# A change to a kernel

A Trainium2 kernel in raw Bass for eight cores. Each change is traced through the code before it is run; then its result is given, and at the end why.

## The inputs

From the reference program:

~~~python
kernel_name = 'mk_recurrent_d1_jaxref_2048_cbf732'
def setup_inputs(seed: int = 0):
    np.random.seed(seed)
    _w = jnp.asarray
    def _L0_attn_setup():
        import jax, jax.numpy as jnp
        import numpy as np
        D_MODEL = 2048
        NHEAD = 16
        LN_EPS = 1e-05
        key = jax.random.key(seed)
        ks = jax.random.split(key, 6)
        scale = 1.0 / np.sqrt(D_MODEL)
        return {'x': jax.random.normal(ks[0], (4, 4096, D_MODEL), dtype=jnp.float32), 'Wq': jax.random.normal(ks[1], (D_MODEL, D_MODEL), dtype=jnp.float32) * scale, 'Wv': jax.random.normal(ks[2], (D_MODEL, D_MODEL), dtype=jnp.float32) * scale, 'Wg': jax.random.normal(ks[3], (D_MODEL, D_MODEL), dtype=jnp.float32) * scale, 'Wo': jax.random.normal(ks[4], (D_MODEL, D_MODEL), dtype=jnp.float32) * scale, 'beta': jnp.full((NHEAD,), -0.2, dtype=jnp.float32), 'ln_g': jnp.ones((D_MODEL,), dtype=jnp.float32), 'ln_b': jnp.zeros((D_MODEL,), dtype=jnp.float32)}
    _L0_attn_in = _L0_attn_setup()
    def _L0_ffn_setup():
        import jax, jax.numpy as jnp
        import numpy as np
        DIM = 2048
        INNER = 4 * DIM
        EPS = 1e-05
        def simple_rms_norm(x):
            d = x.shape[-1]
            n = jnp.linalg.norm(x, axis=-1, keepdims=True)
            return x / jnp.maximum(n, 1e-12) * jnp.sqrt(jnp.asarray(d, x.dtype))
        def activation_quant(x):
            scale = 127.0 / jnp.clip(jnp.max(jnp.abs(x), axis=-1, keepdims=True), EPS)
            return jnp.clip(jnp.round(x * scale), -128, 127) / scale
        def weight_quant(w):
            scale = 1.0 / jnp.clip(jnp.mean(jnp.abs(w)), EPS)
            return jnp.clip(jnp.round(w * scale), -1, 1) / scale
        def ste(x, q):
            return x + jax.lax.stop_gradient(q - x)
        def bitlinear158(x, w):
            xn = simple_rms_norm(x)
            xq = ste(xn, activation_quant(xn))
            wq = ste(w, weight_quant(w))
            return jnp.einsum('bsi,oi->bso', xq, wq)
        key = jax.random.key(seed)
        k1, k2, k3 = jax.random.split(key, 3)
        x = jax.random.normal(k1, (4, 2048, DIM), dtype=jnp.float32)
        w1 = jax.random.normal(k2, (INNER, DIM), dtype=jnp.float32) * DIM ** (-0.5)
        w2 = jax.random.normal(k3, (DIM, INNER), dtype=jnp.float32) * INNER ** (-0.5)
        return {'x': x, 'w1': w1, 'w2': w2}
    _L0_ffn_in = _L0_ffn_setup()
    _d = {
        "L0_attn_x": _L0_attn_in["x"],
        "L0_attn_Wq": _L0_attn_in["Wq"],
        "L0_attn_Wv": _L0_attn_in["Wv"],
        "L0_attn_Wg": _L0_attn_in["Wg"],
        "L0_attn_Wo": _L0_attn_in["Wo"],
        "L0_attn_beta": _L0_attn_in["beta"],
        "L0_attn_ln_g": _L0_attn_in["ln_g"],
        "L0_attn_ln_b": _L0_attn_in["ln_b"],
        "L0_ffn_w1": _L0_ffn_in["w1"],
        "L0_ffn_w2": _L0_ffn_in["w2"],
    }
    _x0 = _d["L0_attn_x"]
    _d["L0_attn_x"] = jax.random.normal(jax.random.fold_in(jax.random.key(seed), 1), (2, 16384, 2048), dtype=_x0.dtype)
    del _x0
    return _d
~~~

## The kernel

This version passes the check below. Parts that the changes do not touch are left out, as marked.

~~~python
import numpy as np
import ml_dtypes
import concourse.bass as bass
import concourse.mybir as mybir
from concourse.bass_utils import run_bass_kernel_spmd
from contextlib import ExitStack
F32 = mybir.dt.float32
BF16 = mybir.dt.bfloat16
FP8 = mybir.dt.float8e4
I32 = mybir.dt.int32
AF = mybir.ActivationFunctionType
ALU = mybir.AluOpType
# ... lines 13 to 16 left out
TOK = 4096
# ... lines 18 to 21 left out
SQD = 45.254833995939045
# ... lines 23 to 29 stand in the diff
EARLY_AT = (0, 4, 10)
# ... lines 31 to 33 left out
        self.sem, self.n, self.table = sem, 0, table
    def up(self, *name, k=1):
        self.n += k
        if name:
            self.table[name] = self.n
        return k
    def mark(self, *name):
        self.table[name] = self.n
    def at(self, *name):
        return self.table.get(name, 1)
# ... lines 44 to 50 stand in the diff
    return [ABS_BASE[st] + g for g in share(ABS_SHARE[st], s)]
# ... lines 52 to 55 left out
    return [k for k in range(12, 25) if slot_step(k) == s]
# ... lines 57 to 62 stand in the diff
    return share(QUANT_SHARE[st], s)
def ring_attn(hf, st, c):
    return 64 * hf + 16 * st + c
# ... lines 66 to 83 left out
def quad_tile(qd, t):
    a, pz = divmod(qd, 2)
# ... lines 86 to 108 left out
def _program(nc, tables):
# ... lines 110 to 128 left out
    with ExitStack() as ctx:
        base = (nc.sbuf_base + 63) // 64 * 64
        spot = [0]
        def at(name, width, dtyp, off):
            return nc.alloc_sbuf_tensor_at(name, [128, width], dtyp, offset=base + off)
        OX, OY, ORING, OZ = 0, 65536, 131072, 147456
        OXT, OROW, OMACC, OBG, OQST, OP, OSM = 163840, 172032, 176128, 178176, 194560, 198656, 206848
        xn = at("xn", 32768, BF16, OX)
        y = at("y", 32768, BF16, OY)
        wr = [at(f"wr{i}", 2048, BF16, ORING + 4096 * i) for i in range(4)]
        sumy = at("sumy", 2048, F32, OZ)
        sumq = at("sumq", 2048, F32, OZ + 8192)
        xs = [at(f"xs{i}", 2048, F32, OZ + 8192 * i if i < 2 else OY + 8192 * (i - 2)) for i in range(4)]
        xt = [at(f"xt{i}", 512, F32, OXT + 2048 * i) for i in range(4)]
        xti = [at(f"xti{i}", 512, I32, OXT + 2048 * i) for i in range(4)]
        meanb = at("meanb", 512, F32, OROW)
        rsb = at("rsb", 512, F32, OROW + 2048)
        macc = [at("macc0", 512, F32, OMACC), at("macc1", 512, F32, OP + 4096)]
        bg = [at(f"bg{i}", 1024, F32, OBG + 4096 * i) for i in range(4)]
        bgi = [at(f"bgi{i}", 1024, I32, OBG + 4096 * i) for i in range(4)]
# ... lines 149 to 165 left out
        vt = [at(f"vt{i}", 512, F32, OX + 49152 + 2048 * i) for i in range(2)]
        sg = [at(f"sg{i}", 512, F32, OX + 53248 + 2048 * i) for i in range(2)]
        sin = [at(f"sin{i}", 512, BF16, OX + 57344 + 1024 * i) for i in range(4)]
# ... lines 169 to 175 left out
        sg4 = [at(f"sg4{i}", 512, F32, OX + 53248 + 2048 * i if i < 2 else OQST + 2048 * (i - 2)) for i in range(4)]
# ... lines 177 to 182 left out
        xres = [at(f"xres{i}", 512, F32, OP + 2048 * i) for i in range(4)]
# ... lines 184 to 218 left out
        BASE = [small(f"BASE{i}", 64, BF16) for i in range(2)]
        zsum = small("zsum", 8)
        cons = small("cons", 2)
        wcol = small("wcol", 8)
        fh = small("fh", 32)
        assert OSM + spot[0] <= 212800, spot[0]
        ps = [ctx.enter_context(nc.psum_tensor(f"ps{i}", [128, 512], F32)) for i in range(8)]
        def tally(name):
            return Tally(ctx.enter_context(nc.semaphore(name)), tables.setdefault(name, {}))
        T = tally("t_done")
        V = tally("v_done")
        S = tally("s_done")
# ... lines 231 to 234 left out
        P = tally("p_done")
        PF = [[tally(f"pref_loaded{h}{j}") for j in range(4)] for h in range(5)]
        BG = [tally(f"bg_loaded{i}") for i in range(4)]
# ... lines 238 to 241 left out
        XR = [tally(f"res_loaded{i}") for i in range(4)]
        SI = [tally(f"s_loaded{i}") for i in range(4)]
# ... lines 244 to 246 left out
        def xn_at(c, n):
            return xn[:, 2048 * c + 512 * n:2048 * c + 512 * n + 512]
        def y_at(c, n):
            return y[:, 2048 * c + 512 * n:2048 * c + 512 * n + 512]
        def tok(t, n):
            return t[:, 512 * n:512 * n + 512]
# ... lines 253 to 259 left out
        def unit(dram, blk, u):
            hi, th = QUADRANT[u // 4]
            oc = 8 * hi + 2 * (u % 4)
# ... lines 263 to 284 left out
        def sync(b):
            def load_x(n, m):
                i = 4 * n + m
                if n == 4 and m < 2:
                    b.wait_ge(V.sem, V.at("yg", 0, 63))
                elif i >= 4:
                    b.wait_ge(V.sem, V.at("xst", i - 4 if i < 6 else i - 2))
                r = 512 * n + 128 * m
                k = xs_at(i)
                b.dma_start(out=xs[k][:, :], in_=x_d[r:r + 128, :]).then_inc(XS[k].sem, XS[k].up("x", i, k=16))
# ... lines 295 to 309 stand in the diff
                if g < 4:
                    b.wait_ge(T.sem, T.at("pz", 22))
                elif g < 260:
# ... lines 313 to 315 left out
                b.dma_start(out=bg[g % 4][:, :], in_=bg_src(k)).then_inc(BG[g % 4].sem, BG[g % 4].up("bg", g, k=16))
# ... lines 317 to 337 left out
            for st in (GV, GG, GO):
                for s in range(64):
# ... lines 340 to 353 stand in the diff
                        load_pair(QUANT_BASE[st] + j)
                    if st == GO and s % 2 == 1:
# ... lines 356 to 359 left out
                b.wait_ge(T.sem, T.at("blk", r - 4))
# ... lines 361 to 393 left out
        def pool(b):
# ... lines 395 to 397 left out
                    b.wait_ge(T.sem, T.at("blk", r - 4))
                b.dma_start(out=wr[r % 4][:, :], in_=W_d[st][c]).then_inc(RG[r % 4].sem, RG[r % 4].up("w", r, k=16))
            def load_pref(g):
                old = home_before(g)
                if old >= 0:
                    b.wait_ge(T.sem, T.at("pz", old))
                elif PREF_HOME[g] == 4:
# ... lines 405 to 407 left out
                    b.dma_start(out=t[:, :], in_=xp_d[128 * i:128 * i + 128, :]).then_inc(sem.sem, sem.up("p", i, k=16))
# ... lines 409 to 415 stand in the diff
                if c == 0:
                    b.tensor_copy(tok(sumy, n), y_at(c, n)).then_inc(P.sem, P.up("sumy", hf, s))
                else:
                    b.wait_ge(P.sem, P.at("sumy", hf, s - 4))
                    b.tensor_tensor(tok(sumy, n), tok(sumy, n), y_at(c, n), ALU.add).then_inc(P.sem, P.up("sumy", hf, s))
# ... lines 421 to 424 left out
                    b.wait_ge(P.sem, P.at("sumq", hf, s - 4))
                b.tensor_tensor(tok(sumq, n), tok(sumq, n), sqt[s % 2][:, :], ALU.add).then_inc(P.sem, P.up("sumq", hf, s))
# ... lines 427 to 447 left out
            for k in range(16, 128):
                if k + 3 < 128:
                    load_w((k + 3) // 64, (k + 3) // 16 % 4, (k + 3) % 16)
                hf, st, c = k // 64, k // 16 % 4, k % 16
                if st == GV:
                    for s in range(4 * c, 4 * c + 4):
                        add_sum(hf, s)
# ... lines 455 to 460 stand in the diff
            for i in range(2):
                b.wait_ge(SS[i].sem, SS[i].at("s", 1, 14 + i))
            def load_xq(blk, c):
                i = 128 + 16 * blk + c
                b.wait_ge(V.sem, V.at("xqi", i - 4))
                b.wait_ge(S.sem, S.at("xq", i - 4))
                b.dma_start(out=xt[i % 4][:, :], in_=xT_d[blk, c]).then_inc(XP[i % 4].sem, XP[i % 4].up("xt", i, k=16))
# ... lines 468 to 478 left out
                        b.wait_ge(T.sem, T.at("up", 0, 63))
# ... lines 480 to 488 left out
            def load_units(blk, x):
                for j in range(4):
                    u = 4 * x + j
                    b.wait_ge(OS[j].sem, OS[j].n)
                    b.dma_start(out=two(xres[j][:, :]), in_=unit(xT_d, blk, u)).then_inc(XR[j].sem, XR[j].up("x", blk, u, k=16))
                    hi, th = QUADRANT[x]
                    oc, t0 = 8 * hi + 2 * j, 512 * (blk % 4) + 256 * th
                    b.dma_start(out=two(sin[j][:, :]), in_=s_d[blk // 4, oc:oc + 2, :, t0:t0 + 256].rearrange("o p t -> p o t")
# ... lines 497 to 508 stand in the diff
                b.dma_start(out=unit(out_d, blk, u), in_=two(xres[j][:, :])).then_inc(OS[j].sem, OS[j].up("o", blk, u, k=16))
# ... lines 510 to 518 left out
            for pz in range(4):
                for j in range(4):
                    oc = 4 * pz + j
                    if pz > 0:
                        b.wait_ge(OS[j].sem, OS[j].n)
                    b.dma_start(out=xres[j][:, :], in_=xT_d[0, oc]).then_inc(XR[j].sem, XR[j].up("x", 0, oc, k=16))
                    b.dma_start(out=sin[j][:, :], in_=s_d[0, oc, :, 0:512]).then_inc(SI[j].sem, SI[j].up("s", 0, oc, k=16))
                for qd in QUADS[pz]:
                    for i in range(5):
                        store_combo(qd, i)
# ... lines 529 to 535 stand in the diff
                    if blk == 1:
# ... lines 537 to 549 left out
        def vector(b):
            def own():
                b.wait_ge(V.sem, V.n)
# ... lines 553 to 555 left out
            def x_sub(n, m):
                i = 4 * n + m
                h = xs_at(i)
                b.wait_ge(XS[h].sem, XS[h].at("x", i))
                own()
                for k in range(4):
                    b.bn_stats(bst[:, 6 * k:6 * k + 6], xs[h][:, 512 * k:512 * k + 512]
                               ).then_inc(V.sem, V.up("xst", i))
                own()
                b.bn_aggr(mv[:, 2 * m:2 * m + 2], bst[:, :]).then_inc(V.sem, V.up())
                if m == 3:
                    own()
                    b.tensor_copy(MEAN[:, 4 * n:4 * n + 4], mv[:, 0:8:2]).then_inc(V.sem, V.up())
                    own()
                    b.tensor_copy(VAR[:, 4 * n:4 * n + 4], mv[:, 1:8:2]).then_inc(V.sem, V.up("xvar", n))
            def x_rows(n, banks):
                b.wait_ge(T.sem, T.at("bmean", n))
# ... lines 573 to 579 stand in the diff
            def x_max(n, c):
                i = 16 * n + c
# ... lines 582 to 587 stand in the diff
                    b.tensor_tensor(acc[:, :], acc[:, :], xsq[i % 2][:, :], ALU.max).then_inc(V.sem, V.up("xmax", i))
            def x_chunk(n, c):
                i = 16 * n + c
                t = xt[i % 4]
                b.wait_ge(XT[i % 4].sem, XT[i % 4].at("xt", i))
                own()
# ... lines 594 to 604 stand in the diff
                own()
                b.reciprocal(f[:, 16:24], f[:, 8:16]).then_inc(V.sem, V.up())
                own()
                b.scalar_tensor_tensor(f[:, 16:24], f[:, 0:8], 0.5, f[:, 16:24], ALU.mult, ALU.mult).then_inc(V.sem, V.up())
                own()
                b.scalar_tensor_tensor(f[:, 8:16], f[:, 8:16], 0.5, f[:, 16:24], ALU.mult, ALU.add).then_inc(V.sem, V.up())
            def x_final(n, bank):
                cc = slice(4 * n, 4 * n + 4)
                b.wait_ge(T.sem, T.at("mtr", n))
                own()
                b.reduce_max(fx[:, 0:4], ps[bank][:, :].rearrange("p (m f) -> p m f", m=4), AX.X
                             ).then_inc(V.sem, V.up("xmx", n))
                b.tensor_tensor(fx[:, 4:8], RS[:, cc], RS[:, cc], ALU.mult).then_inc(V.sem, V.up())
                own()
                b.scalar_tensor_tensor(fx[:, 4:8], VAR[:, cc], float(D), fx[:, 4:8], ALU.mult, ALU.mult
                                       ).then_inc(V.sem, V.up())
                own()
                b.tensor_scalar(fx[:, 0:8], fx[:, 0:8], 1e-34, None, ALU.max).then_inc(V.sem, V.up("xn2", n))
                b.wait_ge(S.sem, S.at("xnrm", n))
                refine(fx)
                own()
                b.tensor_scalar(fx[:, 12:16], fx[:, 12:16], 1e-12, None, ALU.max).then_inc(V.sem, V.up())
                own()
                b.reciprocal(fx[:, 16:20], fx[:, 12:16]).then_inc(V.sem, V.up())
                own()
                b.tensor_scalar(fx[:, 16:20], fx[:, 16:20], SQD, None, ALU.mult).then_inc(V.sem, V.up())
                own()
                b.tensor_tensor(fx[:, 20:24], fx[:, 8:12], RS[:, cc], ALU.mult).then_inc(V.sem, V.up())
                own()
                b.tensor_tensor(fx[:, 20:24], fx[:, 20:24], fx[:, 16:20], ALU.mult).then_inc(V.sem, V.up())
                own()
                b.tensor_scalar(fx[:, 20:24], fx[:, 20:24], 1e-5, None, ALU.max).then_inc(V.sem, V.up())
                own()
                b.reciprocal(fx[:, 0:4], fx[:, 20:24]).then_inc(V.sem, V.up())
                b.tensor_scalar(E1[:, cc], fx[:, 20:24], 1.0 / 127.0, None, ALU.mult).then_inc(V.sem, V.up())
                own()
                b.scalar_tensor_tensor(fx[:, 0:4], fx[:, 16:20], 127.0, fx[:, 0:4], ALU.mult, ALU.mult
                                       ).then_inc(V.sem, V.up())
                own()
                b.tensor_tensor(AQ[:, cc], fx[:, 0:4], RS[:, cc], ALU.mult).then_inc(V.sem, V.up("xfin", n))
# ... lines 645 to 697 left out
                b.wait_ge(X.sem, X.at("xt", i))
# ... lines 699 to 701 left out
                b.tensor_tensor(xti[i % 4][:, :], xt[i % 4][:, :], rsb[:, :], ALU.mult).then_inc(V.sem, V.up("xqi", i))
# ... lines 703 to 726 left out
            b.wait_ge(T.sem, T.at("pz", 23))
# ... lines 728 to 740 left out
# ... lines 741 to 753 stand in the diff
            def quant_share(st, s, n=64):
                for j in (quant_steps(st, s) if n == 64 else share(QUANT_SHARE[st], s, n)):
                    quant_pair(QUANT_BASE[st] + j)
            for hf in range(2):
                if hf == 1:
                    b.wait_ge(S.sem, S.at("abs", 255))
                    own()
                    b.reduce_sum(wcol[:, 0:1], absw[:, 0:128], AX.X).then_inc(V.sem, V.up())
                    b.reduce_sum(wcol[:, 1:2], absw[:, 128:256], AX.X).then_inc(V.sem, V.up("wtot"))
                    b.wait_ge(T.sem, T.at("wtot"))
                    own()
# ... lines 765 to 773 stand in the diff
                        quant_share(Q, s)
                for s, (c, n) in enumerate(steps(hf, GV)):
# ... lines 776 to 779 left out
                    b.wait_ge(T.sem, T.at("mm", hf, GV, s))
# ... lines 781 to 798 left out
                b.wait_ge(P.sem, P.at("sumq", hf, 63))
                for n in range(4):
                    own()
                    b.tensor_tensor(nrmt[n % 2][:, :], tok(sumy, n), tok(sumy, n), ALU.mult).then_inc(V.sem, V.up())
                    b.wait_ge(T.sem, T.at("ymsq", hf, n))
                    own()
                    b.scalar_tensor_tensor(tok(sumq, n), ps[4 + n][:, :], 1.0 / D, nrmt[n % 2][:, :],
# ... lines 806 to 812 stand in the diff
                    b.wait_ge(V.sem, V.at("nrm2", hf, s))
                    b.scalar_tensor_tensor(y_at(c1, n1), nrmt[s % 2][:, :], lnb[:, c1:c1 + 1], gate[s % 4][:, :],
                                           ALU.add, ALU.mult).then_inc(V.sem, V.up("yg", hf, s))
                for s, (c, n) in enumerate(steps(hf, GG)):
                    own()
                    b.tensor_tensor(nrmt[s % 2][:, :], y_at(c, n), tok(sumy, n), ALU.subtract
                                    ).then_inc(V.sem, V.up("nrm1", hf, s))
# ... lines 820 to 825 stand in the diff
                        quant_share(GG, s)
# ... lines 827 to 844 stand in the diff
# ... lines 845 to 847 left out
                        quant_share(GO, s)
# ... lines 849 to 852 left out
                b.wait_ge(T.sem, T.at("up", blk, ic))
# ... lines 854 to 859 left out
            def up_stats(blk, ic):
# ... lines 861 to 871 left out
                elif blk > 0:
                    b.tensor_tensor(hsum[p][:, :], hsum[p][:, :], hsq[i % 2][:, :], ALU.add
                                    ).then_inc(V.sem, V.up("acc", blk, ic))
# ... lines 875 to 900 stand in the diff
# ... lines 901 to 919 left out
            def t_ops(blk, p, k0, k1):
                (ha, ta, sign), (hb, tb) = (T_PAIR[p][0] + (T_PAIR[p][2],)), T_PAIR[p][1]
                for kc in range(k0, k1):
# ... lines 923 to 926 left out
                        b.wait_ge(T.sem, T.at("blk", ring_down(blk, 8 * p0 + 2 * a0 + 1)))
                    b.tensor_tensor(t_at(t), h_at(blk, 32 * ha + kc)[:, 256 * ta:256 * ta + 256],
                                    h_at(blk, 32 * hb + kc)[:, 256 * tb:256 * tb + 256],
                                    ALU.add if sign > 0 else ALU.subtract).then_inc(V.sem, V.up("t", blk, p, kc))
            def part(t, i):
                return t[:, 512 * i:512 * i + 512]
# ... lines 933 to 939 stand in the diff
                b.tensor_tensor(two(vt[u % 2][:, :]), two(vt[u % 2][:, :]), e2_half(QUADRANT[u // 4][1]), ALU.mult
# ... lines 941 to 1069 left out
        def scalar(b):
            def own():
                b.wait_ge(S.sem, S.n)
# ... lines 1073 to 1078 left out
            def x_rs(n):
                b.wait_ge(V.sem, V.at("xvar", n))
                own()
                b.activation(lnv[:, :], VAR[:, 4 * n:4 * n + 4], AF.Ln, bias=eps).then_inc(S.sem, S.up())
                own()
                b.activation(RS[:, 4 * n:4 * n + 4], lnv[:, :], AF.Exp, scale=-0.5).then_inc(S.sem, S.up("xrs", n))
            def x_nrm(n):
                b.wait_ge(V.sem, V.at("xn2", n))
                b.activation(fx[:, 8:16], fx[:, 0:8], AF.Sqrt).then_inc(S.sem, S.up("xnrm", n))
            def x_sq(n, c):
                i = 16 * n + c
                b.wait_ge(V.sem, V.at("xc", i))
                if i >= 2:
                    b.wait_ge(V.sem, V.at("xmax", i - 2))
                b.activation(xsq[i % 2][:, :], xt[i % 4][:, :], AF.Square).then_inc(S.sem, S.up("xsq", i))
# ... lines 1094 to 1108 left out
            def pref_base(g):
# ... lines 1110 to 1112 left out
                    b.wait_ge(T.sem, T.at("pz", g - 2))
                for jj in range(4):
                    b.activation(BASE[p][:, 16 * jj:16 * jj + 16], expc[p][:, 16 * jj:16 * jj + 16], AF.Exp,
                                 bias=pbias[p][:, jj:jj + 1]).then_inc(S.sem, S.up("base", g))
# ... lines 1117 to 1123 left out
            def evac(hf, st, s, c, n, bank):
                b.wait_ge(T.sem, T.at("mm", hf, st, s))
                if st == Q:
                    if hf == 1 and s == 0:
                        b.wait_ge(T.sem, T.at("mm", 0, GO, 63))
# ... lines 1129 to 1135 left out
                else:
# ... lines 1137 to 1140 left out
                    b.activation(sst[c % 2][:, 512 * n:512 * n + 512], ps[bank][:, :], AF.Copy
                                 ).then_inc(S.sem, S.up("ev", hf, st, s))
            def absmean(st, s):
                for g in abs_share(st, s):
# ... lines 1145 to 1150 stand in the diff
                for c in range(16):
                    x_sq(n, c)
# ... lines 1153 to 1184 left out
            def q_conv(blk, c):
                i = 128 + 16 * blk + c
                b.wait_ge(V.sem, V.at("xqi", i))
                if blk < 2 and c == 0:
                    b.wait_ge(T.sem, T.at("mm", 1, GG, 63))
                b.activation(xq[blk % 2][:, 512 * c:512 * c + 512], xti[i % 4][:, :], AF.Copy
                             ).then_inc(S.sem, S.up("xq", i))
# ... lines 1192 to 1200 stand in the diff
                        b.wait_ge(P.sem, P.at("sumq", hf, s - 2))
                    if hf == 1 and s < 2:
                        b.wait_ge(SS[1].sem, SS[1].at("s", 0, 15))
                    if c == 0:
                        b.activation(tok(sumq, n), y_at(c, n), AF.Square).then_inc(S.sem, S.up("ysq", hf, s))
                    else:
# ... lines 1207 to 1237 stand in the diff
                i = 64 * blk + ic
# ... lines 1239 to 1255 left out
                    square(blk, ic)
# ... lines 1257 to 1262 stand in the diff
                                q_conv(blk + 1, k)
# ... lines 1264 to 1271 left out
                for n in range(128 if blk else 64):
# ... lines 1273 to 1283 left out
                    else:
                        kc, th = half_of(n)
                        b.activation(h_at(blk, kc)[:, 256 * th:256 * th + 256], qh[n % 4][:, :], AF.Copy
# ... lines 1287 to 1289 left out
                for u in range(16):
# ... lines 1291 to 1303 stand in the diff
            b.wait_ge(V.sem, V.at("init"))
            def spread(bank, src, n):
                for m in range(4):
                    mm = b.matmul(ps[bank][:, 128 * m:128 * m + 128], wide(src[:, 4 * n + m:4 * n + m + 1]), ident[:, :],
                                  start=True, stop=True)
                return mm
            def x_rows(n, banks):
                b.wait_ge(S.sem, S.at("xrs", n))
                if n > 0:
                    b.wait_ge(V.sem, V.at("rsb", n - 1))
                spread(banks[0], MEAN, n).then_inc(T.sem, T.up("bmean", n))
                spread(banks[1], RS, n).then_inc(T.sem, T.up("brs", n))
            def x_maxes(n, bank):
                b.wait_ge(V.sem, V.at("xmax", 16 * n + 15))
                for m in range(4):
                    mm = b.matmul(ps[bank][:, 128 * m:128 * m + 128], macc_of(n)[:, 128 * m:128 * m + 128], ident[:, :],
                                  start=True, stop=True)
                mm.then_inc(T.sem, T.up("mtr", n))
            def pref_group(g):
                b.wait_ge(S.sem, S.at("base", g))
                for jj in range(4):
                    i = 4 * g + jj
                    for k in range(4):
                        mm = b.matmul(ps[4 + k][0:16, :], BASE[g % 2][:, 16 * jj:16 * jj + 16],
# ... lines 1328 to 1337 left out
                mm.then_inc(T.sem, T.up("mm", hf, st, s))
# ... lines 1339 to 1357 left out
                    b.wait_ge(P.sem, P.at("xn", 16 * n + 15))
# ... lines 1359 to 1375 left out
            for dc in range(16):
                mm = b.matmul(ps[7][:, 16 * dc:16 * dc + 16], zb[0:16, 128 * dc:128 * dc + 128], id16[0:16, :],
# ... lines 1378 to 1380 left out
            for hf in range(2):
                if hf == 1:
                    for s, (c, n) in enumerate(steps(1, Q)):
                        if s == 1:
# ... lines 1385 to 1394 stand in the diff
                    if s >= 4:
                        b.wait_ge(V.sem, V.at("scan", hf, s - 4))
                    else:
                        b.wait_ge(S.sem, S.at("ev", hf, Q, 63))
                        b.wait_ge(V.sem, V.at("xmx", 3 if hf == 0 else 7))
                    if hf == 0 and n == 0:
# ... lines 1401 to 1403 left out
                        for dc in range(16):
                            mm = b.matmul(ps[4][:, c:c + 1], wr[r % 4][:, 128 * dc:128 * dc + 128],
                                          zT[:, 16 * dc + c:16 * dc + c + 1], start=(dc == 0), stop=(dc == 15))
                        mm.then_inc(T.sem, T.up("carry", c))
                    project(hf, GV, s, c, n, s % 4)
                for s, (c, n) in enumerate(steps(hf, GG)):
                    if s >= 4:
                        b.wait_ge(S.sem, S.at("ev", hf, GG, s - 4))
# ... lines 1412 to 1435 stand in the diff
                    if c == 0:
                        b.wait_ge(V.sem, V.at("yg", hf, 60 + n))
                    project(hf, GO, s, c, n, s % 4)
            def up(blk, ic):
                r = ring_up(blk, ic // 2)
                bank = up_bank(blk, ic)
                if ic >= EARLY + 4 or 4 <= ic < EARLY:
                    b.wait_ge(V.sem, V.at("u", blk, ic - 4))
                elif ic >= EARLY and blk == 0:
                    b.wait_ge(S.sem, S.at("ev", 1, GO, 60 + ic - EARLY))
                elif ic >= EARLY and blk == 1:
                    b.wait_ge(V.sem, V.at("v", 0, 8 + ic - EARLY))
                elif ic >= EARLY:
                    b.wait_ge(V.sem, V.at("sum", blk - 1, 8 + ic - EARLY))
                elif blk == 0:
                    b.wait_ge(V.sem, V.at("qrow", 1, 2))
                elif blk == 1:
                    b.wait_ge(V.sem, V.at("u", 0, EARLY - 4 + ic))
                elif blk == 2:
                    b.wait_ge(V.sem, V.at("qrow", 2, 2))
                else:
                    b.wait_ge(V.sem, V.at("u", blk - 1, 60 + ic))
                if ic % 2 == 0:
                    b.wait_ge(RF[r % 4].sem, RF[r % 4].at("w", r))
                if ic == 0:
                    b.wait_ge(S.sem, S.at("xq", 128 + 16 * blk + 15))
                for dc in range(16):
                    mm = b.matmul(ps[bank][:, :], wf[r % 4][:, 2048 * (ic % 2) + 128 * dc:2048 * (ic % 2) + 128 * dc + 128],
                                  xq[blk % 2][:, 512 * dc:512 * dc + 512], start=(dc == 0), stop=(dc == 15))
                mm.then_inc(T.sem, T.up("up", blk, ic))
                if ic % 2 == 1:
                    T.mark("blk", r)
# ... lines 1468 to 1503 left out
                        mm.then_inc(T.sem, T.up("blk", r))
# ... lines 1505 to 1556 left out
                            mm.then_inc(T.sem, T.up("blk", r))
# ... lines 1558 to 1594 left out
        xc = np.ascontiguousarray(x[seq, t0:t0 + TOK])
# ... lines 1596 to 1610 left out
~~~

## The check

Each version is built for the chip and then run in the instruction-level simulator with its race detector on. The run must end, and the outputs must be finite and agree with the reference within bounds. A version can fail by a data race, a semaphore race, a deadlock, NaN or inf, wrong values, a read of memory that it has not written, or a refusal by the build. The simulator fills memory that was never written with NaN and refuses most reads of bytes that still belong to an earlier tile.

## Change 1, to the kernel above

~~~diff
--- before.py
+++ after.py
@@ -23,7 +23,7 @@
 SQI = 90.50966799187809
 Q, GV, GG, GO = 0, 1, 2, 3
 ABS_SHARE = {0: 24, 1: 90, 2: 100, 3: 42}
-QUANT_SHARE = {0: 42, 1: 16, 2: 14, 3: 32, 4: 24}
+QUANT_SHARE = {0: 36, 1: 20, 2: 20, 3: 32, 4: 20}
 EARLY = 8
 NE = EARLY // 2
 SPLIT = 5
@@ -44,7 +44,7 @@
 def share(total, s, steps=64):
     return range(total * s // steps, total * (s + 1) // steps)
 ABS_BASE = {0: 0, 1: 24, 2: 114, 3: 214}
-QUANT_BASE = {0: 0, 1: 42, 2: 58, 3: 72, 4: 104}
+QUANT_BASE = {0: 0, 1: 36, 2: 56, 3: 76, 4: 108}
 def abs_share(st, s):
     if st == 0:
         return [ABS_BASE[0] + g for g in share(ABS_SHARE[0], s - 48, 16)] if s >= 48 else []
@@ -57,6 +57,10 @@
 def home_before(g):
     old = [i for i in range(g) if PREF_HOME[i] == PREF_HOME[g]]
     return old[-1] if old else -1
+def o0_step(i):
+    return 5 + i * 58 // 63
+def o0_chunks(s):
+    return [divmod(i + 64, 16) for i in range(64) if o0_step(i) == s]
 def quant_steps(st, s):
     if st == Q:
         return share(QUANT_SHARE[Q], s, 56) if s < 56 else []
@@ -295,15 +299,15 @@
             def load_xt(n, c):
                 i = 16 * n + c
                 if i >= 4:
-                    if i < 68:
-                        b.wait_ge(P.sem, P.at("xn", i - 4))
-                    else:
-                        b.wait_ge(V.sem, V.at("xn", i - 4))
+                    b.wait_ge(P.sem, P.at("xn", i - 4))
                     b.wait_ge(S.sem, S.at("xsq", i - 4))
                 b.dma_start(out=xt[i % 4][:, :], in_=xT_d[n, c]).then_inc(XT[i % 4].sem, XT[i % 4].up("xt", i, k=16))
             def load_xq(blk, c):
                 i = 128 + 16 * blk + c
-                b.wait_ge(V.sem, V.at("xn", i - 4) if i < 132 else V.at("xqi", i - 4))
+                if i < 132:
+                    b.wait_ge(P.sem, P.at("xn", i - 4))
+                else:
+                    b.wait_ge(V.sem, V.at("xqi", i - 4))
                 b.wait_ge(S.sem, S.at("xq", i - 4) if i >= 132 else S.at("xsq", i - 4))
                 b.dma_start(out=xt[i % 4][:, :], in_=xT_d[blk, c]).then_inc(XT[i % 4].sem, XT[i % 4].up("xt", i, k=16))
             def load_bg(g, k):
@@ -340,14 +344,14 @@
                     for g in abs_share(st, s):
                         load_bg(g, g)
                     if st == GO:
-                        n, r = 4 + s // 16, s % 16
                         if s < 4:
                             load_x(4, s)
-                        if n < 7 and r in (8, 10, 12, 14):
-                            load_x(n + 1, (r - 8) // 2)
-                        if r >= 8:
-                            load_xt(n, 2 * (r - 8))
-                            load_xt(n, 2 * (r - 8) + 1)
+                            load_xt(4, s)
+                        for n, c in o0_chunks(s):
+                            if (n, c) < (7, 12):
+                                load_xt(n + (c + 4) // 16, (c + 4) % 16)
+                            if n < 7 and c in (1, 2, 5, 8):
+                                load_x(n + 1, (1, 2, 5, 8).index(c))
             for st in range(4):
                 for s in range(64):
                     for j in quant_steps(st, s):
@@ -409,7 +413,9 @@
             def x_norm(n, c):
                 i = 16 * n + c
                 b.wait_ge(V.sem, V.at("xc", i))
-                b.tensor_tensor(xn_at(c, n), xt[i % 4][:, :], rsb[:, :], ALU.mult).then_inc(P.sem, P.up("xn", i))
+                if n >= 4 and c == 0:
+                    b.wait_ge(T.sem, T.at("mm", 0, GG, 60 + n - 4))
+                b.tensor_tensor(xn_at(c, n % 4), xt[i % 4][:, :], rsb[:, :], ALU.mult).then_inc(P.sem, P.up("xn", i))
             def add_sum(hf, s):
                 c, n = divmod(s, 4)
                 b.wait_ge(V.sem, V.at("y", hf, s))
@@ -455,6 +461,10 @@
                         if c > 0:
                             add_square(hf, s)
                 if st == GO:
+                    if hf == 0:
+                        for s in range(4 * c, 4 * c + 4):
+                            for xnn, xc in o0_chunks(s):
+                                x_norm(xnn, xc)
                     b.wait_ge(S.sem, S.at("ev", hf, GO, 4 * c + 3))
                     b.dma_start(out=s_d[hf, c], in_=sst[c % 2][:, :]
                                 ).then_inc(SS[c % 2].sem, SS[c % 2].up("s", hf, c, k=16))
@@ -497,12 +507,13 @@
                                 ).then_inc(SI[j].sem, SI[j].up("s", blk, u, k=16))
             def finish(blk, u):
                 j = u % 4
+                t = sg4[j if blk else j % 2]
                 b.wait_ge(S.sem, S.at("silu", blk, u))
                 b.wait_ge(SI[j].sem, SI[j].at("s", blk, u))
-                b.tensor_tensor(sg4[j][:, :], sg4[j][:, :], sin[j][:, :], ALU.mult).then_inc(P.sem, P.up("gs", blk, u))
+                b.tensor_tensor(t[:, :], t[:, :], sin[j][:, :], ALU.mult).then_inc(P.sem, P.up("gs", blk, u))
                 b.wait_ge(XR[j].sem, XR[j].at("x", blk, u))
                 b.wait_ge(P.sem, P.at("gs", blk, u))
-                b.tensor_tensor(xres[j][:, :], xres[j][:, :], sg4[j][:, :], ALU.add).then_inc(P.sem, P.up("fin", blk, u))
+                b.tensor_tensor(xres[j][:, :], xres[j][:, :], t[:, :], ALU.add).then_inc(P.sem, P.up("fin", blk, u))
             def store_unit(blk, u):
                 j = u % 4
                 b.wait_ge(P.sem, P.at("fin", blk, u))
@@ -529,7 +540,8 @@
                     load_quad(qd + 1)
                 for j in range(4):
                     oc = 4 * pz + j
-                    b.wait_ge(V.sem, V.at("out", 0, oc))
+                    finish(0, oc)
+                    b.wait_ge(P.sem, P.at("fin", 0, oc))
                     b.dma_start(out=out_d[0, oc], in_=xres[j][:, :]).then_inc(OS[j].sem, OS[j].up("o", 0, oc, k=16))
             for blk in range(1, 8):
                 for ic in range(EARLY, 64):
@@ -573,7 +585,7 @@
                 own()
                 b.tensor_copy(meanb[:, :], ps[banks[0]][:, :]).then_inc(V.sem, V.up("meanb", n))
                 b.wait_ge(T.sem, T.at("brs", n))
-                if 0 < n <= 4:
+                if n > 0:
                     b.wait_ge(P.sem, P.at("xn", 16 * n - 1))
                 own()
                 b.tensor_copy(rsb[:, :], ps[banks[1]][:, :]).then_inc(V.sem, V.up("rsb", n))
@@ -582,6 +594,8 @@
                 b.wait_ge(S.sem, S.at("xsq", i))
                 own()
                 acc = macc_of(n)
+                if c == 0 and n > 4:
+                    b.wait_ge(T.sem, T.at("mtr", n - 1))
                 if c == 0:
                     b.tensor_copy(acc[:, :], xsq[i % 2][:, :]).then_inc(V.sem, V.up("xmax", i))
                 else:
@@ -594,11 +608,6 @@
                 b.tensor_tensor(t[:, :], t[:, :], meanb[:, :], ALU.subtract).then_inc(V.sem, V.up("xc", i))
                 if c > 0:
                     x_max(n, c - 1)
-                if n >= 4:
-                    if c == 0:
-                        b.wait_ge(T.sem, T.at("mm", 0, GG, 60 + n - 4))
-                    b.wait_ge(V.sem, V.at("xc", i))
-                    b.tensor_tensor(xn_at(c, n % 4), t[:, :], rsb[:, :], ALU.mult).then_inc(V.sem, V.up("xn", i))
                 if c == 15:
                     x_max(n, c)
             def refine(f):
@@ -741,13 +750,9 @@
             def quant_pair(j):
                 for hh in range(2):
                     g = 256 + 2 * j + hh
-                    b.wait_ge(BG[g % 4].sem, BG[g % 4].at("bg", g))
-                    col = wcol[:, 4:5] if j < 64 else wcol[:, 5:6]
-                    own()
-                    b.tensor_scalar(bgi[g % 4][:, :], bg[g % 4][:, :], col, None, ALU.mult).then_inc(V.sem, V.up())
+                    b.wait_ge(S.sem, S.at("qs", g))
                     if hh == 0 and j >= 2:
                         b.wait_ge(QS[j % 2].sem, QS[j % 2].at("q", j - 2))
-                    own()
                     b.tensor_scalar(qst[j % 2][:, 1024 * hh:1024 * hh + 1024], bgi[g % 4][:, :], 1.0, -1.0,
                                     ALU.min, ALU.max, saturate=False).then_inc(V.sem, V.up("qf", g))
                 V.mark("quant", j)
@@ -765,9 +770,9 @@
                     b.tensor_scalar(wcol[:, 2:4], ps[4][:, 0:2], 1.0 / (INNER * D), 1e-5, ALU.mult, ALU.max
                                     ).then_inc(V.sem, V.up("wmean"))
                     own()
-                    b.reciprocal(wcol[:, 4:6], wcol[:, 2:4]).then_inc(V.sem, V.up())
+                    b.reciprocal(wcol[:, 4:6], wcol[:, 2:4]).then_inc(V.sem, V.up("wscale"))
                     for s in range(64):
-                        if s == 4:
+                        if s == 0:
                             x_final(7, 5)
                             own()
                             b.tensor_scalar(E1[:, :], E1[:, :], wcol[:, 2:3], None, ALU.mult).then_inc(V.sem, V.up("e1"))
@@ -806,7 +811,6 @@
                                            ALU.mult, ALU.subtract).then_inc(V.sem, V.up())
                     own()
                     b.tensor_scalar(tok(sumq, n), tok(sumq, n), 0.0, None, ALU.max).then_inc(V.sem, V.up("yvar", hf, n))
-                b.wait_ge(S.sem, S.at("yrs", hf))
                 def gated(s):
                     c1, n1 = divmod(s, 4)
                     b.wait_ge(S.sem, S.at("ev", hf, GG, s))
@@ -820,6 +824,8 @@
                     if s > 0:
                         gated(s - 1)
                     b.wait_ge(V.sem, V.at("nrm1", hf, s))
+                    if s < 4:
+                        b.wait_ge(S.sem, S.at("yrs", hf, s))
                     b.scalar_tensor_tensor(nrmt[s % 2][:, :], nrmt[s % 2][:, :], lng[:, c:c + 1], tok(sumq, n),
                                            ALU.mult, ALU.mult).then_inc(V.sem, V.up("nrm2", hf, s))
                     if hf == 1:
@@ -827,18 +833,16 @@
                 gated(63)
                 for s in range(64):
                     if hf == 0:
-                        n, r = 4 + s // 16, s % 16
                         if s < 4:
                             x_sub(4, s)
-                        if r == 3 and n > 4:
-                            x_final(n - 1, 5)
-                        if r == 7:
-                            x_rows(n, (6, 7))
-                        if r >= 8:
-                            x_chunk(n, 2 * (r - 8))
-                            x_chunk(n, 2 * (r - 8) + 1)
-                        if n < 7 and r in (9, 11, 13, 15):
-                            x_sub(n + 1, (r - 9) // 2)
+                        for n, c in o0_chunks(s):
+                            if c == 0:
+                                x_rows(n, (6, 7))
+                            x_chunk(n, c)
+                            if n > 4 and c == 3:
+                                x_final(n - 1, 5)
+                            if n < 7 and c in (1, 4, 7, 10):
+                                x_sub(n + 1, (1, 4, 7, 10).index(c))
                     else:
                         if s in (3, 36):
                             q_rows(s // 32, (5, 6, 7))
@@ -875,26 +879,13 @@
             def down_evac(blk, pz):
                 def scale(j):
                     b.wait_ge(T.sem, T.at("down", blk, pz))
+                    if 4 * pz + j >= 2:
+                        b.wait_ge(S.sem, S.at("silu", blk, 4 * pz + j - 2))
                     own()
                     b.tensor_tensor(vt[j % 2][:, :], ps[4 * (pz % 2) + j][:, :], e2b[:, :], ALU.mult
                                     ).then_inc(V.sem, V.up("v", blk, 4 * pz + j))
-                def finish(j):
-                    oc = 4 * pz + j
-                    b.wait_ge(S.sem, S.at("silu", blk, oc))
-                    b.wait_ge(SI[j].sem, SI[j].at("s", blk, oc))
-                    b.tensor_tensor(sg[j % 2][:, :], sg[j % 2][:, :], sin[j][:, :], ALU.mult).then_inc(V.sem, V.up())
-                    b.wait_ge(XR[j].sem, XR[j].at("x", blk, oc))
-                    own()
-                    b.tensor_tensor(xres[j][:, :], xres[j][:, :], sg[j % 2][:, :], ALU.add
-                                    ).then_inc(V.sem, V.up("out", blk, oc))
-                scale(0)
-                scale(1)
-                finish(0)
-                scale(2)
-                finish(1)
-                scale(3)
-                finish(2)
-                finish(3)
+                for j in range(4):
+                    scale(j)
             def combo(qd, piece):
                 i, q = divmod(piece, 4)
                 k = (5 * qd + i) % 4
@@ -933,7 +924,7 @@
             def out_unit(blk, u, x, y):
                 if u >= 2:
                     b.wait_ge(S.sem, S.at("silu", blk, u - 2))
-                elif blk > 1:
+                else:
                     b.wait_ge(S.sem, S.at("silu", blk - 1, 14 + u))
                 b.tensor_tensor(vt[u % 2][:, :], x, y, ALU.add).then_inc(V.sem, V.up("sum", blk, u))
                 b.wait_ge(V.sem, V.at("sum", blk, u))
@@ -1145,6 +1136,15 @@
                     b.wait_ge(BG[g % 4].sem, BG[g % 4].at("bg", g))
                     b.activation(bg[g % 4][:, :], bg[g % 4][:, :], AF.Abs, accum_out=absw[:, g:g + 1]
                                  ).then_inc(S.sem, S.up("abs", g))
+            def quant_scale(st, s, n=64):
+                for j in (quant_steps(st, s) if n == 64 else share(QUANT_SHARE[st], s, n)):
+                    j += QUANT_BASE[st]
+                    for g in (256 + 2 * j, 257 + 2 * j):
+                        b.wait_ge(BG[g % 4].sem, BG[g % 4].at("bg", g))
+                        if g == 256:
+                            b.wait_ge(V.sem, V.at("wscale"))
+                        b.activation(bgi[g % 4][:, :], bg[g % 4][:, :], AF.Copy,
+                                     scale=wcol[:, 4:5] if j < 64 else wcol[:, 5:6]).then_inc(S.sem, S.up("qs", g))
             order = q0_steps()
             x_rs(0)
             for n in range(4):
@@ -1192,9 +1192,11 @@
             for hf in range(2):
                 if hf == 1:
                     for s, (c, n) in enumerate(steps(1, Q)):
-                        if s == 4:
+                        if s == 2:
                             x_nrm(7)
                         evac(1, Q, s, c, n, s % 4)
+                        if s >= 2:
+                            quant_scale(Q, s - 2)
                 for s, (c, n) in enumerate(steps(hf, GV)):
                     b.wait_ge(V.sem, V.at("y", hf, s))
                     if s >= 6:
@@ -1207,31 +1209,37 @@
                         b.activation(sqt[s % 2][:, :], y_at(c, n), AF.Square).then_inc(S.sem, S.up("ysq", hf, s))
                     if hf == 0:
                         absmean(GV, s)
+                    else:
+                        quant_scale(GV, s)
                 for s, (c, n) in enumerate(steps(hf, GG)):
                     evac(hf, GG, s, c, n, s % 4)
                     if s == 3:
-                        b.wait_ge(V.sem, V.at("yvar", hf, 3))
-                        b.activation(sumq[:, :], sumq[:, :], AF.Ln, bias=eps).then_inc(S.sem, S.up())
-                        own()
-                        b.activation(sumq[:, :], sumq[:, :], AF.Exp, scale=-0.5).then_inc(S.sem, S.up("yrs", hf))
+                        for k in range(4):
+                            b.wait_ge(V.sem, V.at("yvar", hf, k))
+                            b.activation(tok(sumq, k), tok(sumq, k), AF.Ln, bias=eps).then_inc(S.sem, S.up())
+                            own()
+                            b.activation(tok(sumq, k), tok(sumq, k), AF.Exp, scale=-0.5).then_inc(S.sem, S.up("yrs", hf, k))
                     if hf == 0:
                         absmean(GG, s)
+                    else:
+                        quant_scale(GG, s)
                 for s, (c, n) in enumerate(steps(hf, GO)):
-                    if hf == 0:
-                        xnn, r = 4 + s // 16, s % 16
-                        if r == 3 and xnn > 4:
-                            x_nrm(xnn - 1)
-                        if r == 5:
-                            x_rs(xnn)
-                        if r >= 8:
-                            x_sq(xnn, 2 * (r - 8))
-                            x_sq(xnn, 2 * (r - 8) + 1)
                     evac(hf, GO, s, c, n, s % 4)
                     if hf == 0:
+                        if s == 4:
+                            x_rs(4)
+                        for xnn, xc in o0_chunks(s):
+                            x_sq(xnn, xc)
+                            if xnn > 4 and xc == 3:
+                                x_nrm(xnn - 1)
+                            if xnn < 7 and xc == 11:
+                                x_rs(xnn + 1)
                         absmean(GO, s)
-                    elif s % 2 == 1 and s > 3:
-                        k = (s - 5) // 2
-                        q_conv(k // 16, k % 16)
+                    else:
+                        if s % 2 == 1 and s > 3:
+                            k = (s - 5) // 2
+                            q_conv(k // 16, k % 16)
+                        quant_scale(GO, s)
             for k in (30, 31):
                 q_conv(1, k % 16)
             def square(blk, ic):
@@ -1257,6 +1265,8 @@
             for blk in range(8):
                 for ic in range(EARLY if blk else 0, 64):
                     up_act(blk, ic)
+                    if blk == 0 and ic % 2 == 1:
+                        quant_scale(4, ic // 2, 32)
                     if 1 <= blk < 7:
                         for k in range(16):
                             if q_step(blk, k) == ic:
@@ -1291,13 +1301,13 @@
                     b.wait_ge(V.sem, V.at("v", blk, u))
                     if blk == 0:
                         if u >= 2:
-                            b.wait_ge(V.sem, V.at("out", 0, u - 2))
-                        b.activation(sg[u % 2][:, :], vt[u % 2][:, :], AF.Silu).then_inc(S.sem, S.up("silu", 0, u))
+                            b.wait_ge(P.sem, P.at("fin", 0, u - 2))
+                        b.activation(sg4[u % 2][:, :], vt[u % 2][:, :], AF.Silu).then_inc(S.sem, S.up("silu", 0, u))
                     else:
                         if u >= 4:
                             b.wait_ge(P.sem, P.at("fin", blk, u - 4))
-                        elif blk > 1:
-                            b.wait_ge(P.sem, P.at("fin", blk - 1, 12 + u))
+                        else:
+                            b.wait_ge(P.sem, P.at("fin", blk - 1, 12 + u if blk > 1 else 15))
                         b.activation(sg4[u % 4][:, :], vt[u % 2][:, :], AF.Silu).then_inc(S.sem, S.up("silu", blk, u))
         def tensor(b):
             b.wait_ge(CL.sem, CL.at("all"))
@@ -1385,10 +1395,9 @@
                             b.wait_ge(V.sem, V.at("wtot"))
                             b.matmul(ps[4][:, 0:2], ones[:, :], wcol[:, 0:2], start=True, stop=True
                                      ).then_inc(T.sem, T.up("wtot"))
-                        if s == 3:
                             x_maxes(7, 5)
                         b.wait_ge(S.sem, S.at("ev", 1, Q, s - 4) if s >= 4 else S.at("ev", 0, GO, 60 + s))
-                        b.wait_ge(V.sem, V.at("xn", 16 * (4 + n) + 15))
+                        b.wait_ge(P.sem, P.at("xn", 16 * (4 + n) + 15))
                         project(1, Q, s, c, n, s % 4)
                 for s, (c, n) in enumerate(steps(hf, GV)):
                     r = ring_attn(hf, GV, c)
@@ -1412,24 +1421,26 @@
                     else:
                         b.wait_ge(V.sem, V.at("scan", hf, 60 + s))
                     project(hf, GG, s, c, n, s % 4)
-                    if s == 3:
-                        b.wait_ge(P.sem, P.at("sumy", hf, 63))
+                    if s == 2:
                         for k in range(4):
+                            b.wait_ge(P.sem, P.at("sumy", hf, 60 + k))
                             b.matmul(ps[4 + k][:, :], ones[:, :], tok(sumy, k), start=True, stop=True
                                      ).then_inc(T.sem, T.up("ymean", hf, k))
-                    if s == 4:
-                        b.wait_ge(P.sem, P.at("sumq", hf, 63))
+                    if s == 3:
                         for k in range(4):
+                            b.wait_ge(P.sem, P.at("sumq", hf, 60 + k))
                             b.wait_ge(V.sem, V.at("ymean", hf, k))
                             b.matmul(ps[4 + k][:, :], ones[:, :], tok(sumq, k), start=True, stop=True
                                      ).then_inc(T.sem, T.up("ymsq", hf, k))
                 for s, (c, n) in enumerate(steps(hf, GO)):
                     if hf == 0:
-                        xnn, r = 4 + s // 16, s % 16
-                        if r == 2 and xnn > 4:
-                            x_maxes(xnn - 1, 5)
-                        if r == 7:
-                            x_rows(xnn, (6, 7))
+                        if s == 5:
+                            x_rows(4, (6, 7))
+                        for xnn, xc in o0_chunks(s):
+                            if xnn > 4 and xc == 0:
+                                x_maxes(xnn - 1, 5)
+                            if xnn < 7 and xc == 15:
+                                x_rows(xnn + 1, (6, 7))
                     elif s in (2, 34):
                         q_rows(s // 32, (5, 6, 7))
                     b.wait_ge(S.sem, S.at("ev", hf, GO, s - 4) if s >= 4 else S.at("ev", hf, GG, 60 + s))
~~~

### Trace

1. Hunks in order.
- `QUANT_SHARE`, `QUANT_BASE`: new split of the 128 quant pairs.
- `o0_step`, `o0_chunks`: place chunks (4,0)..(7,15) on GO steps.
- Sync `load_xt`, `load_xq`: `xt` slot reuse waits on P "xn".
- Sync GO loop: `load_x`, `load_xt` follow `o0_chunks`.
- Pool `x_norm`: serves n≥4, writes `xn_at(c, n % 4)`.
- Pool GO loop: `x_norm` calls before the `s_d` store.
- Pool `finish`: `t = sg4[j if blk else j % 2]`, now called for blk 0, P "fin".
- Vector `x_rows`, `x_max`, `x_chunk`: new waits on P "xn" and T "mtr"; xn product removed.
- Vector `quant_pair`: scaling leaves, waits S "qs"; V "wscale"; `x_final(7, 5)` at s==0.
- Vector GG: "yrs" per n. Vector GO: new schedule, banks 5, 6, 7.
- `down_evac`, `out_unit`: "silu" waits guard `vt`.
- Scalar: `quant_scale` writes `bgi`; `x_nrm(7)` at s==2; "yrs" split; GO schedule; silu waits on P "fin".
- Tensor: `x_maxes(7, 5)` at s==1; `ymean` at s==2, `ymsq` at s==3; GO schedule.

2. Constants. 36+20+20+32+20 = 128, and the bases 0, 36, 56, 76, 108 are the running sums. For Q, `quant_steps` spreads 36 pairs over s<56. The scalar calls `quant_scale(Q, s - 2)` for arguments 0..61, which covers 0..55. Stage 4 uses `ic // 2` = 0..31 with n=32, giving j = 108..127.

3. `o0_step(i) = 5 + i*58//63`: i=0→5, 1→5, 2→6, 15→18, 16→19, 31→33, 32→34, 47→48, 48→49, 63→63. All 64 chunks fall in steps 5..63. Sync preloads `load_xt(4, 0..3)` (indices 64..67), then index+4 while `(n, c) < (7, 12)`; the last is (7,11)→127. Each index loads once.

4. `xt` slot reuse. Is `xt[i % 4]` reloaded under a reader? The last readers are the pool `x_norm` and the scalar `x_sq`, and `load_xt` waits on P "xn" i−4 and S "xsq" i−4. `load_xq` for i=128..131 waits on the same pair for 124..127. All those names are now raised by the pool. The pool operands `xn`, `xt`, `rsb` lie in SBUF.

5. Does the pool's GO loop form a cycle? At c=1 it runs `x_norm` for steps 4..7, then waits "ev" 7 and stores. `x_norm(i)` needs V "xc" i, which needs load i (P "xn" i−4) and `x_max(i-1)` (S "xsq" i−1, issued after the scalar evac of its step). Evac s writes `sst[c % 2]` and can depend only on a store of an earlier c, which the pool issues first. Weight loads `load_w(k+3)` precede the `x_norm` calls of step k. At the n boundary, scalar `x_rs(5)` follows (4,11) and waits "xvar" 5, raised by `x_sub(5, 3)` after vector chunk (4,10). Tensor `x_rows(5)` at step 18 waits "xrs" 5, and evac 18 follows it; vector chunk (4,15) needs only `x_sq(4,14)`, i=14, step 17. No cycle.

6. `rsb`, `meanb`, banks 6 and 7. The vector overwrites `rsb` after `P.at("xn", 16 * n - 1)`. The pool reads the new `rsb` after "xc" 16n, which follows `own()` over the copy. For n = 5 to 7, tensor `x_rows(n)` waits "rsb" n−1, the last read of banks 6 and 7. For n=4, `x_rs(4)` at scalar step 4 precedes tensor step 5, and evac 4 needs "mm" 4.

7. Bank 5 and `macc`. `x_max` for c==0, n>4 waits "mtr" n−1 before overwriting the accumulator; tensor issues `x_maxes(4, 5)` at step 19, waiting "xmax" 79. Is `x_maxes(5, 5)` at step 34 ordered after the `reduce_max` of bank 5 in `x_final(4)`? It waits "xmax" 95, counted on V after "xmx" 4 at chunk (5,3). The same holds for `x_maxes(7, 5)`: "xmax" 127 follows `x_final(6)` at (7,3). `x_nrm(4)` follows `x_sq(5,3)`, which needs only "xc" 83, raised before `x_final(4)`.

8. Second-half Q. Tensor s==1: waits "wtot", matmul into `ps[4]`, `x_maxes(7, 5)`. Vector: "wtot", "wscale", `x_final(7)`, which waits S "xnrm" 7. Scalar: evac 0, evac 1, then `x_nrm(7)` at s==2, needing "xn2" 7 and so "mtr" 7. "mtr" 7 is issued before project 1 and needs no evac of this stage. The first pair is j=0 at share step 1 (36·2//56 = 1), scalar s=3, with `V.at("wscale")` at g=256. `project(1, Q)` waits P "xn" 16(4+n)+15.

9. `bg` ring. Slot g%4: load, scalar scale in place (`bgi` aliases `bg`, same element size), vector clamp after `S.at("qs", g)`, raising "qf" g. The reload wait for g≥260 is left out; the removed vector multiply came before "qf" and no name disappears. Of the removed `own()` pair, the second ordered multiply before clamp, now "qs". `qst` reuse keeps its QS wait. Could the scalar stall on load g while the vector needs the scalar? The scalar scales pair j at a step no earlier than the vector's share step, and load g needs clamp g−4 of pair j−2. In GG the first pair is at s=3 (20·4//64 = 1), after the "yrs" loop on the scalar; the vector reaches it after "yrs" 3. No cycle shows.

10. Rounding. The fp32→int32 conversion moves from a vector `tensor_scalar` to `activation` with `AF.Copy` and a pointer `scale`. The Trainium skill ("ScalarE: Activation LUTs") states that scale may be a per-partition pointer applied as one fused multiply-add. On int32 output rounding and on Copy with a pointer scale the Trainium skill does not say. A truncating conversion would zero most ternary weights; the printed lines do not decide it.

11. GG statistics. `ymean` k waits "sumy" 60+k, the last add for `tok(sumy, k)`. Banks 4..7 were last used for "carry" in `ps[4]`, whose reader precedes the "scan" 62 wait at s==2 on V. `ymsq` k waits V "ymean" k and "sumq" 60+k. Scalar Ln/Exp on `tok(sumq, k)` waits "yvar" k; the vector reads it at s=k after "yrs" k, with n = s%4. Does the scalar write `sumq` while the vector reads other columns? The ranges are disjoint. Evac 3 needs "mm" 3, issued before the `ymsq` matmuls.

12. Block 0 finish. `vt[j % 2]` is rewritten after "silu" u−2; the parity matches since 4·pz is even. Silu writes `sg4[u % 2]`, the old `sg` bytes, after P "fin" u−2. The pool `finish` waits "silu", SI, XR, "gs", and the store waits "fin". The removed vector `finish` carried the SI and XR waits; `sin[j]` and `xres[j]` reloads wait OS[j], which follows "fin". The pool runs `store_combo` for pz before `finish`; vector `scale(2)` of pz waits "silu" 4pz, needing "fin" 4pz−2 of the previous pz. `scale(0)` of pz+1 waits "silu" 4pz+2, needing "fin" 4pz. If the vector placed combos of `QUADS[pz]` after `down_evac(0, pz+1)` this would lock; that ordering is left out.

13. Block 1 entry. `out_unit` waits "silu" (0, 14+u) for `vt`. Silu u<4 waits "fin" (0,15), after every block 0 use of `sg4[0..1]`; `sg4[2..3]` alias the `qst` region, whose last clamp is stage 4.

14. Weighing. No printed line gives a certain fault. Open points, in order met: build acceptance of Copy with pointer scale and int32 output, its rounding, the vector combo order in block 0. The riskiest new access is the pool read of `rsb` and `xt` across n boundaries, closed by `b.wait_ge(P.sem, P.at("xn", 16 * n - 1))` and the `load_xt` wait. The version is expected to pass.

Verdict before the run: it passes the check (chance of passing: 62 in 100).

### Result

The version passed the check. It also gave the right result on a Trainium2 chip.

## Why change 1 passed

A near version read memory that it had not written, or went out of bounds:

~~~text
RuntimeError: Attempt to read data for sbuf tensor sg40_148 (id: 111) accessed memory that's potentially conflicting with
  - sg0_129 (line 137, 
~~~

From that version to this one:

~~~diff
--- before.py
+++ after.py
@@ -1303,5 +1303,5 @@
                         if u >= 2:
                             b.wait_ge(P.sem, P.at("fin", 0, u - 2))
-                        b.activation(sg[u % 2][:, :], vt[u % 2][:, :], AF.Silu).then_inc(S.sem, S.up("silu", 0, u))
+                        b.activation(sg4[u % 2][:, :], vt[u % 2][:, :], AF.Silu).then_inc(S.sem, S.up("silu", 0, u))
                     else:
                         if u >= 4:
~~~

The easiest place to break was block 0's hand-off from the scalar silu to the pool `finish`. The change moves `finish` to the pool, where `t = sg4[j if blk else j % 2]` is read, while the earlier silu wrote `sg[u % 2]`. The two names cover the same bytes: `sg` sits at `OX + 53248 + 2048 * i`, and `sg4` has that offset for `i < 2`. The simulator tracks bytes by tensor, and it refuses most reads through one name of bytes last written through another. That rule comes from the message, which names `sg40` as the tensor read and `sg0` as the conflicting owner. The first printed read of `sg4[0]` is `b.tensor_tensor(t[:, :], t[:, :], sin[j][:, :], ALU.mult)` in `finish(0, 0)`. This version writes `b.activation(sg4[u % 2][:, :], vt[u % 2][:, :], AF.Silu)`, so writer and reader share one name and one parity (`j = u % 4`, so `j % 2` equals `u % 2`). In the earlier kernel the vector `finish` read `sg[j % 2]`, matching its writer. Ordering is the same in both versions: the pool waits `S.at("silu", blk, u)`, and silu waits `P.at("fin", 0, u - 2)`. The addresses are equal, so the near version would likely compute correctly on a chip (not run).

The trace in hindsight. Step 12 decided it, pairing silu's `sg4[u % 2]` with the pool `finish` and its "fin" wait, though it treated the rename only as "the old `sg` bytes"; step 14 ranked `rsb` and `xt` as riskier. Step 5 is false in two places. `x_chunk` raises "xc" i before it calls `x_max(n, c - 1)`, so for c > 0 "xc" i follows `x_max` of i−2, not of i−1. Chunk (4,15) also runs `x_max(n, c)` under `if c == 15`, so it needs `x_sq(4, 15)`, issued after evac 18. No cycle results, because tensor `x_rows(5)` at step 18 waits only "xrs" 5 and "rsb" 4. Step 4 is wrong that the pool raises all the names: "xsq" stays on the scalar engine. Step 7's count of step 34 holds (5 + 1856//63 = 34), but `x_sq(5, 3)` also waits "xmax" 81, which is likewise raised before `x_final(4)`. Step 11 names "carry" as the last use of banks 4..7; as printed it stands under `if hf == 0 and n == 0`, and in the second half the "wtot" matmul writes `ps[4]` and `x_maxes(7, 5)` writes bank 5 later. Steps 5 and 6 (evac's waits), 9 (the g≥260 reload), 11 (the "carry" reader), 12 (combo order) and 13 (`qst` placement) rested on left-out lines. The simulator and chip results settle Copy with a pointer scale into int32, its rounding, and the combo order.

To carry over. When a consumer moves to another engine and reads through a different tensor that aliases the same SBUF offset, check that the producer writes under that same tensor name and slot index before the first read.
